# A change to a kernel

A Trainium2 kernel in raw Bass. Each change is traced through the code before it is run; then its result is given, and at the end why.

## The inputs

From the reference program:

~~~python
kernel_name = 'mk_macaron_d1_jaxref_r8_0c277a'
_drawn_inputs = setup_inputs
def setup_inputs(seed: int=0):
    np.random.seed(seed)
    _w = jnp.asarray
    def _L0_attn_setup():
        import jax, jax.numpy as jnp
        import numpy as np
        DIM_HEAD = 128
        HEADS = 16
        SCALE = DIM_HEAD ** (-0.5)
        def rotate_half(t):
            x1, x2 = jnp.split(t, 2, axis=-1)
            return jnp.concatenate((-x2, x1), axis=-1)
        def apply_rope(pos, t):
            return t * jnp.cos(pos) + rotate_half(t) * jnp.sin(pos)
        key = jax.random.key(seed)
        k0, k1, k2, k3 = jax.random.split(key, 4)
        b, n, dim = (2, 256, 256)
        inner = HEADS * DIM_HEAD
        return {'x': jax.random.normal(k0, (b, n, dim), jnp.float32), 'Wq': jax.random.normal(k1, (dim, inner), jnp.float32) * 0.02, 'Wkv': jax.random.normal(k2, (dim, 2 * DIM_HEAD), jnp.float32) * 0.02, 'Wout': jax.random.normal(k3, (inner, dim), jnp.float32) * 0.02}
    _L0_attn_in = _L0_attn_setup()
    def _L0_ffn_setup():
        import jax, jax.numpy as jnp
        import numpy as np
        B, S, H = (2, 256, 256)
        E, K, F = (32, 4, 176)
        FS = 704
        EPS = 1e-06
        CAP = 128
        key = jax.random.key(seed)
        ks = jax.random.split(key, 10)
        s = 0.02
        return {'hidden_states': jax.random.normal(ks[0], (B, S, H), jnp.float32), 'w_norm': 1.0 + 0.02 * jax.random.normal(ks[1], (H,), jnp.float32), 'w_router': s * jax.random.normal(ks[2], (H, E), jnp.float32), 'w_gate': s * jax.random.normal(ks[3], (E, H, F), jnp.float32), 'w_up': s * jax.random.normal(ks[4], (E, H, F), jnp.float32), 'w_down': s * jax.random.normal(ks[5], (E, F, H), jnp.float32), 'sw_gate': s * jax.random.normal(ks[6], (H, FS), jnp.float32), 'sw_up': s * jax.random.normal(ks[7], (H, FS), jnp.float32), 'sw_down': s * jax.random.normal(ks[8], (FS, H), jnp.float32), 'w_shared_gate': s * jax.random.normal(ks[9], (H, 1), jnp.float32)}
    _L0_ffn_in = _L0_ffn_setup()
    _d = {'L0_attn_x': _L0_attn_in['x'], 'L0_attn_Wq': _L0_attn_in['Wq'], 'L0_attn_Wkv': _L0_attn_in['Wkv'], 'L0_attn_Wout': _L0_attn_in['Wout'], 'L0_ffn_w_norm': _L0_ffn_in['w_norm'], 'L0_ffn_w_router': _L0_ffn_in['w_router'], 'L0_ffn_w_gate': _L0_ffn_in['w_gate'], 'L0_ffn_w_up': _L0_ffn_in['w_up'], 'L0_ffn_w_down': _L0_ffn_in['w_down'], 'L0_ffn_sw_gate': _L0_ffn_in['sw_gate'], 'L0_ffn_sw_up': _L0_ffn_in['sw_up'], 'L0_ffn_sw_down': _L0_ffn_in['sw_down'], 'L0_ffn_w_shared_gate': _L0_ffn_in['w_shared_gate']}
    _x0 = _d['L0_attn_x']
    _d['L0_attn_x'] = jax.random.normal(jax.random.fold_in(jax.random.key(seed), 1), (2, 1024, 256), dtype=_x0.dtype)
    del _x0
    return _d
def setup_inputs(seed=0):
    import zlib
    import numpy as np
    out = dict(_drawn_inputs(seed))
    spreads = {}
    factors = {'L0_attn_Wq': 8.0,
     'L0_attn_Wkv': 3.587,
     'L0_attn_Wout': 3.387,
     'L0_ffn_w_norm': 8.0,
     'L0_ffn_w_router': 8.0,
     'L0_ffn_w_gate': 8.0,
     'L0_ffn_w_up': 8.0,
     'L0_ffn_w_down': 8.0,
     'L0_ffn_sw_gate': 6.951,
     'L0_ffn_sw_up': 6.852,
     'L0_ffn_sw_down': 6.84,
     'L0_ffn_w_shared_gate': 8.0}
    for name, (base, spread) in spreads.items():
        noise = np.random.default_rng([zlib.crc32(name.encode()), seed]).standard_normal(out[name].shape)
        drawn = base * np.exp(spread * noise) if base else spread * noise
        out[name] = jnp.asarray(drawn.astype(out[name].dtype))
    for name, factor in factors.items():
        out[name] = (out[name] * factor).astype(out[name].dtype)
    return out
~~~

## The kernel

This version passes the check below. Parts that the changes do not touch are left out, as marked.

~~~python
from contextlib import ExitStack
import numpy as np
import concourse.bass as bass
from concourse import mybir
F32 = mybir.dt.float32
F32R = mybir.dt.float32r
F16 = mybir.dt.float16
BF16 = mybir.dt.bfloat16
U32 = mybir.dt.uint32
ALU = mybir.AluOpType
ACT = mybir.ActivationFunctionType
AX = mybir.AxisListType.X
P = 128
BATCH, SEQ, D = 2, 1024, 256
NT = BATCH * SEQ // P
DC = D // P
BLK = 4
# ... lines 18 to 24 stand in the diff
FS = 704
FT = -(-FS // P)
HEADS, DH = 16, 128
HG = 4
SCALE = DH ** -0.5
QT = SEQ // P
UNITS = QT * HEADS // HG
STEPS = (("turn", 0), ("scores", 0), ("project_queries",), ("project",), ("turn", 1), ("scores", 1), ("turn", 2),
         ("values", 0), ("turn", 3), ("scores", 2), ("turn_queries",), ("scores", 3), ("values", 1))
HALVES = 2
HALF = DH // 2
RING = HG + 2
# ... lines 37 to 45 left out
for _name, _n in (("ident", P), ("mask", P), ("before", P), ("cos", QT * HALF), ("sin", QT * HALF),
# ... lines 47 to 51 left out
def constants():
# ... lines 53 to 57 left out
    put("ident", np.eye(P))
# ... lines 59 to 90 left out
def ffn(nc, layer, env):
    ctx = ExitStack()
    def sb(name, shape, dt):
        return ctx.enter_context(nc.sbuf_tensor(f"{name}_{layer}", shape, dt))
    semaphores = []
    def sem(name):
        semaphores.append(nc.alloc_semaphore(name=f"{name}_{layer}"))
        return semaphores[-1]
    with ctx:
        x, const, bank = env["x"], env["const"], env["bank"]
        ident, ones_b, before_b = env["ident"], env["ones_b"], env["before_b"]
# ... lines 102 to 104 left out
        h = sb("h", [P, NT, D], F32)
        xT = [sb(f"xT{k}", [P, DC, NT * P], F32R) for k in range(2)]
        place = env["place"]
        GU, DOWN = 4 * DC * FE, 8 * D
        xTf = place[:, 2 * GU + DOWN:2 * GU + DOWN + DC * BLK * P].rearrange("p (c t) -> p c t", c=DC)
        xr = [sb(f"xr{k}", [P, BLK, D], F32) for k in range(2)]
# ... lines 111 to 127 left out
        idxf = sb("idxf", [P, NT, TOPK], F32)
        onehot = sb("onehot", [P, NT, TOPK, E], BF16)
# ... lines 130 to 132 left out
        wk = sb("wk", [P, NT, TOPK], F32)
        late = diff
        slot = sb("slot", [P, NT, E], F32)
        slotk = sb("slotk", [P, NT, TOPK], F32)
        slotu = sb("slotu", [P, NT * TOPK], U32)
# ... lines 138 to 142 left out
        picked = hot_b[:, :, :, :].rearrange("p t e b -> p (t e b)").bitcast(F32)\
            .rearrange("p (t k e) -> p t k e", t=NT, k=TOPK)
# ... lines 145 to 150 left out
        ws_gate = [sb(f"ws_gate{k}", [P, DC, FT * P], F32R) for k in range(2)]
        ws_up = [sb(f"ws_up{k}", [P, DC, FT * P], F32R) for k in range(2)]
        ws_down = [sb(f"ws_down{k}", [P, FT, D], F32R) for k in range(2)]
        s_gate = [sb(f"s_gate{k}", [P, SBT], F32) for k in range(2)]
        s_upc = [sb(f"s_upc{k}", [P, SBT], F32) for k in range(2)]
        s_val = [sb(f"s_val{k}", [P, SBT], F32) for k in range(2)]
        s_hid = [sb(f"s_hid{k}", [P, FT, SBT], F32R) for k in range(2)]
        s_sum = [sb(f"s_sum{k}", [P, D], F32) for k in range(2)]
        we_gu = [place[:, k * GU:(k + 1) * GU].rearrange("p (e c g f) -> p e c g f", e=2, c=DC, g=2) for k in range(2)]
        we_down = place[:, 2 * GU:2 * GU + DOWN].rearrange("p (k e c d) -> p k e c d", k=2, e=2, c=2)
        xe = [sb(f"xe{k}", [P, D], F32) for k in range(4)]
        xeT = [s_upc[k][:, :].rearrange("p (c t) -> p c t", c=DC) for k in range(2)]
        e_gate = [key[:, :, :].rearrange("p t e -> p (t e)")[:, k * FE:(k + 1) * FE] for k in range(2)]
        e_hid = [table_own[:, :, :, :].rearrange("p g e b -> p (g e b)")[:, k * FE:(k + 1) * FE] for k in range(2)]
        e_hidT = [s_sum[k][0:FH, :].rearrange("p (c t) -> p c t", c=2) for k in range(2)]
        ye = [hot_a[:, 4 * k:4 * k + 4, :, :].rearrange("p t e a -> p (t e a)").bitcast(F32) for k in range(4)]
        back = [xr[0][:, :, :], xr[1][:, :, :], xTf[:, :, :].rearrange("p c (a d) -> p (c a) d", d=D),
                onehot[:, :, :, :].rearrange("p t k e -> p (t k e)").bitcast(F32).rearrange("p (k d) -> p k d", k=TOPK)]
        raw_gate = we_gu[0][:, :, :, :, :].rearrange("p e c g f -> p (e c g f)").rearrange("p (c f) -> p c f", c=DC)
        raw_up = we_gu[1][:, :, :, :, :].rearrange("p e c g f -> p (e c g f)").rearrange("p (c f) -> p c f", c=DC)
        raw_down = we_down[:, :, :, :, :].rearrange("p k e c d -> p (k e c) d")[:, 0:FT, :]
        LAST = FS - (FT - 1) * P
# ... lines 173 to 175 left out
        names = ("moments mv_ready ve_ready rstd_ready msq_ready rrms_ready pool_own h_ready xr_ready xr_turned xTf_ready "
# ... lines 177 to 179 left out
                 "ws_in ws_zero ws_ready sg_done sg_act su_copied s_val_ready s_hi s_lo so_done so_copied so_used row_added back_used out_ready "
                 "xeT_turned xeT_ready gu_done e_act e_hid_ready e_hid_turned e_hidT_ready y_done ye_ready dve_own out_done").split()
        s = {n: sem(n) for n in names}
        xr_saved = [sem(f"xr_saved{k}") for k in range(2)]
        we_in = [sem(f"we_in{k}") for k in range(2)]
        xe_in = [sem(f"xe_in{k}") for k in range(4)]
        ye_out = [sem(f"ye_out{k}") for k in range(4)]
        back_in = [sem(f"back_in{k}") for k in range(4)]
        def load_pair(sp, pair, k):
            g = dram["w_gate"].rearrange("(n e) (c p) f -> n p e c f", e=2, p=P)
            u = dram["w_up"].rearrange("(n e) (c p) f -> n p e c f", e=2, p=P)
            d = dram["w_down"].rearrange("(n e) (c p) f -> n p e c f", e=2, p=FH)
            for q in range(2):
                sp.dma_start(we_gu[k][:, q, :, 0, :], g[one(pair), :, q].rearrange("n p c f -> (n p) c f")).then_inc(we_in[k], 16)
                sp.dma_start(we_gu[k][:, q, :, 1, :], u[one(pair), :, q].rearrange("n p c f -> (n p) c f")).then_inc(we_in[k], 16)
                sp.dma_start(we_down[0:FH, k, q], d[one(pair), :, q].rearrange("n p c f -> (n p) c f")).then_inc(we_in[k], 16)
        block = ctx.enter_context(nc.Block())
        @block.sync
        def _(sp):
            for k in range(4):
                sp.sem_inc(ye_out[k], 16)
            if layer == 0:
# ... lines 202 to 204 left out
            sp.dma_start(raw_down[:, 0:FT - 1, :], dram["sw_down"][0:(FT - 1) * P].rearrange("(c p) f -> p c f", p=P)).then_inc(s["ws_in"], 16)
            sp.dma_start(raw_down[0:LAST, FT - 1, :], dram["sw_down"][(FT - 1) * P:]).then_inc(s["ws_in"], 16)
# ... lines 207 to 217 left out
            def store_y(e, k):
                sp.wait_ge(s["ye_ready"], e + 3)
                sp.dma_start(y_rows[one(e)].rearrange("e c d -> (e c) d"), ye[k]).then_inc(ye_out[k], 16)
            with sp.Fori(0, E // 4 - 1) as it:
                for q in range(4):
                    store_y(it * 4 + q, q)
                    if q % 2:
                        sp.wait_ge(s["y_done"], it * 4 + q + 1)
                        load_pair(sp, it * 2 + q // 2 + 2, q // 2)
            for q in range(4):
                store_y(E - 4 + q, q)
            if layer == 0:
                sp.wait_ge(s["y_done"], E)
                sp.dma_start(env["raw_kv"], dram["Wkv"].rearrange("(c p) f -> p c f", p=P)).then_inc(env["kv_in"], 16)
                sp.dma_start(env["raw_q"], dram["Wq"].rearrange("(c p) f -> p c f", p=P)).then_inc(env["q_in"], 16)
            if layer == 1:
                out_rows = dram["out"].rearrange("(n p) d -> n p d", p=P)
                with sp.Fori(0, NT) as t:
                    sp.wait_ge(s["out_ready"], t + 1)
                    sp.dma_start(out_rows[one(t)].rearrange("n p d -> (n p) d"),
                                 x[:, one(t), :].rearrange("p n d -> p (n d)")).then_inc(s["out_done"], 16)
                sp.wait_ge(s["out_done"], 16 * NT)
            for k in range(4):
# ... lines 241 to 248 stand in the diff
                    nc.gpsimd.memset(w[k][:, :, FS:].bitcast(F32), 0.0).then_inc(s["ws_zero"], 1)
            for k in range(2):
                nc.gpsimd.memset(ws_down[k][:, FT - 1, :].bitcast(F32), 0.0).then_inc(s["ws_zero"], 1)
            pool.wait_ge(s["pool_own"], 1)
            order = [(0, 0), (0, 1), (1, 0), (0, 2), (1, 1), (0, 3), (1, 2), (1, 3)]
            for norm, blk in order:
                b = slice(blk * BLK, (blk + 1) * BLK)
                if norm == 0:
                    pool.wait_ge(s["ve_ready"], blk + 1)
                    nc.gpsimd.tensor_tensor(rstd[:, b], ve[:, b], half_p[:, b], ALU.pow).then_inc(s["rstd_ready"], 1)
# ... lines 259 to 264 stand in the diff
            pool.wait_ge(s["ws_zero"], 6)
# ... lines 266 to 272 stand in the diff
                for f in range(FT):
                    n = blk * FT + f
                    pool.wait_ge(s["su_copied"], n + 1)
                    nc.gpsimd.tensor_tensor(s_val[n % 2][:, :], s_gate[n % 2][:, :], s_upc[n % 2][:, :], ALU.mult).then_inc(s["s_val_ready"], 1)
                    pool.wait_ge(s["s_hi"], n + 1)
                    nc.gpsimd.tensor_tensor(s_hid[1][:, f, :], s_val[n % 2][:, :], s_hid[0][:, f, :].bitcast(F32),
                                            ALU.subtract).then_inc(s["s_lo"], 1)
            def early_sum(blk):
                for q in range(SBT // P):
                    t = blk * (SBT // P) + q
                    pool.wait_ge(s["so_copied"], t + 1)
                    nc.gpsimd.tensor_tensor(h[:, t, :], h[:, t, :], s_sum[t % 2][:, :], ALU.add).then_inc(s["so_used"], 1)
            for blk in range(EARLY):
# ... lines 286 to 288 left out
            early_sum(EARLY - 1)
# ... lines 290 to 292 left out
            for e in range(E):
                k = e % 4
                if e >= 4:
                    pool.wait_ge(s["xeT_turned"], e - 3)
                nc.gpsimd.indirect_dma_start(xe[k][:, :], None, xr_dram[:, :],
                                             bass.IndirectOffsetOnAxis(source[:, e:e + 1], 0)).then_inc(xe_in[k], 16)
            for k in range(4):
                pool.wait_ge(ye_out[k], 16 * E // 4 + 16)
            pool.wait_ge(s["slots_ready"], 1)
            for t in range(NT):
                k = t % 4
                if t >= 4:
                    pool.wait_ge(s["back_used"], t - 3)
                for j in range(TOPK):
                    n = t * TOPK + j
# ... lines 308 to 311 left out
        def _(act):
            act.sem_inc(s["xeT_ready"], 2)
            act.sem_inc(s["e_hidT_ready"], 2)
# ... lines 315 to 321 left out
            def turned_rows(blk):
# ... lines 323 to 326 left out
                for c in range(DC):
                    act.wait_ge(s["xr_turned"], DC * blk + c + 1)
                    nc.scalar.copy(xTf[:, c, :], bank(c)).then_inc(s["xTf_ready"], 1)
                for c in range(DC):
                    nc.scalar.copy(xT[0][:, c, b], bank(c)).then_inc(s["xT_hi"], 1)
                act.wait_ge(s["rT_done"], blk + 1)
                nc.scalar.copy(logitsT[blk % 2][:, :], bank(6)[0:E + 1, :]).then_inc(s["rT_copied"], 1)
# ... lines 334 to 344 left out
            nc.scalar.activation(wk[:, :, :], val8[:, :, 0:TOPK], ACT.Exp).then_inc(s["exps_ready"], 1)
            def shared_gates(blk):
                for f in range(FT):
                    n = blk * FT + f
                    gu = bank(2 + n % 4).rearrange("p (g t) -> p g t", g=2)
                    act.wait_ge(s["sg_done"], n + 1)
                    if n >= 2:
                        act.wait_ge(s["s_val_ready"], n - 1)
                    nc.scalar.activation(s_gate[n % 2][:, :], gu[:, 0, :], ACT.Silu).then_inc(s["sg_act"], 1)
                    if blk < EARLY:
                        nc.scalar.copy(s_upc[n % 2][:, :], gu[:, 1, :]).then_inc(s["su_copied"], 1)
                    act.wait_ge(s["s_val_ready"], n + 1)
                    if f == 0 and blk:
                        act.wait_ge(s["so_done"], blk * (SBT // P))
                    nc.scalar.copy(s_hid[0][:, f, :], s_val[n % 2][:, :]).then_inc(s["s_hi"], 1)
            def early_out(blk):
                for q in range(SBT // P):
                    t = blk * (SBT // P) + q
                    act.wait_ge(s["so_done"], t + 1)
                    act.wait_ge(s["sig_ready"], 1)
                    if t >= 2:
                        act.wait_ge(s["so_used"], t - 1)
                    nc.scalar.activation(s_sum[t % 2][:, :], bank(6 + t % 2)[:, 0:D], ACT.Copy,
                                         scale=sig[:, t:t + 1]).then_inc(s["so_copied"], 1)
# ... lines 369 to 386 stand in the diff
        def _(dve):
            own = Chain(dve, s["dve_own"])
            link = own.link
            dve.sem_inc(s["e_hid_ready"], 2)
            dve.sem_inc(s["ye_ready"], 2)
            def moments(blk):
                b = slice(blk * BLK, (blk + 1) * BLK)
                if layer == 0:
                    dve.wait_ge(env["x_in"][blk], 16)
                    for t in range(blk * BLK, (blk + 1) * BLK):
                        ins = nc.vector.bn_stats(stats[:, t, :], x[:, t, :])
                    link(ins)
# ... lines 399 to 402 left out
            def mean_squares(blk):
                b = slice(blk * BLK, (blk + 1) * BLK)
                dve.wait_ge(s["rstd_ready"], blk + 1)
                link(nc.vector.tensor_tensor(msq[:, b], mv[:, b, 1], rstd[:, b], ALU.mult))
                nc.vector.scalar_tensor_tensor(shift[:, b], mv[:, b, 0], -1.0, rstd[:, b], ALU.mult, ALU.mult)
                link(nc.vector.tensor_tensor(msq[:, b], msq[:, b], rstd[:, b], ALU.mult))
                nc.vector.tensor_scalar(msq[:, b], msq[:, b], RMS_EPS, None, ALU.add).then_inc(s["msq_ready"], 1)
            def rows(blk):
                dve.wait_ge(s["rrms_ready"], blk + 1)
                if layer == 0 and blk == 0:
# ... lines 413 to 416 left out
                for q in range(BLK):
                    t = blk * BLK + q
                    dve.wait_ge(s["h_ready"], t + 1)
                    nc.vector.scalar_tensor_tensor(xr[blk % 2][:, q, :], h[:, t, :], rrms[:, t:t + 1], w_norm[:, :],
                                                   ALU.mult, ALU.mult).then_inc(s["xr_ready"], 1)
            def turned(blk):
                b = slice(blk * BLK * P, (blk + 1) * BLK * P)
                for c in range(DC):
                    dve.wait_ge(s["xT_hi"], DC * blk + c + 1)
                    nc.vector.tensor_tensor(xT[1][:, c, b], xTf[:, c, :], xT[0][:, c, b].bitcast(F32),
                                            ALU.subtract).then_inc(s["xT_lo"], 1)
# ... lines 428 to 448 left out
            nc.vector.tensor_tensor(diff[:, :, :], logits[:, :, 0:E], top[:, :].unsqueeze(2).to_broadcast([P, NT, E]),
                                    ALU.subtract).then_inc(s["diff_ready"], 1)
# ... lines 451 to 459 left out
            link(nc.vector.tensor_copy(idxf[:, :, :], idx8[:, :, 0:TOPK]))
            link(nc.vector.tensor_tensor(onehot[:, :, :, :], col("expert").unsqueeze(1).unsqueeze(1).to_broadcast([P, NT, TOPK, E]),
                                         idxf[:, :, :].unsqueeze(3).to_broadcast([P, NT, TOPK, E]), ALU.is_equal))
# ... lines 463 to 469 left out
            link(nc.vector.tensor_tensor(wk[:, :, :], wk[:, :, :], den[:, :].unsqueeze(2).to_broadcast([P, NT, TOPK]), ALU.mult))
# ... lines 471 to 475 left out
            link(nc.vector.tensor_scalar(late[:, :, :], pos, float(CAP), FAR, ALU.is_ge, ALU.mult))
            link(nc.vector.tensor_tensor(late[:, :, :], pos, late[:, :, :], ALU.add))
            link(nc.vector.scalar_tensor_tensor(key[:, :, :], chosen[:, :, :], -FAR, late[:, :, :], ALU.mult, ALU.add))
            link(nc.vector.tensor_scalar(key[:, :, :], key[:, :, :], FAR, 1024.0, ALU.add, ALU.min))
            link(nc.vector.tensor_scalar(row_a[:, :, :], key[:, :, :], 1.0 / BS, -0.46875, ALU.mult, ALU.add))
            link(nc.vector.tensor_scalar(row_a[:, :, :], row_a[:, :, :], MAGIC, -MAGIC, ALU.add, ALU.add))
            link(nc.vector.tensor_copy(row_ah[:, :, :], row_a[:, :, :]))
            link(nc.vector.scalar_tensor_tensor(row_bh[:, :, :], row_a[:, :, :], -float(BS), key[:, :, :], ALU.mult, ALU.add))
            for g in range(2):
# ... lines 485 to 489 left out
                link(nc.vector.tensor_tensor(hot_a[:, :, :, :], hot_a[:, :, :, :],
                                             token_h[:, :].unsqueeze(2).unsqueeze(2).to_broadcast([P, NT, EG, AS]), ALU.mult))
# ... lines 492 to 496 left out
            link(nc.vector.tensor_tensor(table_own[:, :, :, :], tab,
                                         col("own").unsqueeze(1).unsqueeze(3).to_broadcast([P, 2, EG, BS]), ALU.mult))
            nc.vector.reduce_sum(table[:, :, :], table_own[:, :, :, :].rearrange("p g e b -> p g b e"), axis=AX).then_inc(s["table_ready"], 1)
            dve.wait_ge(s["tableT_done"], 1)
            for g in range(2):
                nc.vector.tensor_copy(tableT[:, :, g * EG:(g + 1) * EG],
                                      bank(1)[0:BS, g * P:(g + 1) * P].rearrange("b (e a) -> b a e", e=EG)).then_inc(s["tableT_ready"], 1)
            link(nc.vector.tensor_tensor(slot[:, :, :], late[:, :, :],
                                         col("first_slot").unsqueeze(1).to_broadcast([P, NT, E]), ALU.add))
            link(nc.vector.tensor_tensor(picked, onehot[:, :, :, :],
                                         slot[:, :, :].unsqueeze(2).to_broadcast([P, NT, TOPK, E]), ALU.mult))
# ... lines 508 to 535 stand in the diff
                    dve.wait_ge(back_in[t % 4], 16 * TOPK * (t // 4 + 1))
                else:
                    dve.wait_ge(s["row_added"], n - t)
                ins = nc.vector.scalar_tensor_tensor(h[:, t, :], back[t % 4][:, j, :], wk[:, t, j:j + 1], h[:, t, :], ALU.mult, ALU.add)
                ins.then_inc(s["row_added" if j < TOPK - 1 else "back_used"], 1)
            def close(t):
                nc.vector.scalar_tensor_tensor(x[:, t, :], h[:, t, :], 0.5, x[:, t, :], ALU.mult, ALU.add).then_inc(s["out_ready"], 1)
            def moments_of(t, closed):
                if layer == 0:
                    dve.wait_ge(s["out_ready"], closed)
                    nc.vector.bn_stats(stats[:, t, :], x[:, t, :])
            dve.wait_ge(s["so_used"], EARLY * (SBT // P))
            n, closed, summed = -LAG, 0, EARLY * (SBT // P)
            def step():
                nonlocal n
                if 0 <= n < NT * TOPK:
                    combine(n)
                n += 1
            def close_all():
                nonlocal closed
                first = closed
                while closed < summed and (closed + 1) * TOPK <= n:
                    dve.wait_ge(s["back_used"], closed + 1)
                    close(closed)
                    closed += 1
                for t in range(first, closed):
                    moments_of(t, t + 1)
            for blk in range(EARLY, SB):
                for f in range(FT):
                    m = blk * FT + f
                    dve.wait_ge(s["sg_act"], m + 1)
                    nc.vector.tensor_tensor(s_val[m % 2][:, :], bank(2 + m % 4)[:, SBT:2 * SBT], s_gate[m % 2][:, :],
                                            ALU.mult).then_inc(s["s_val_ready"], 1)
                    step()
                    dve.wait_ge(s["s_hi"], m + 1)
# ... lines 571 to 580 stand in the diff
                                                   ALU.mult, ALU.add).then_inc(s["so_used"], 1)
                summed += SBT // P
                dve.wait_ge(s["so_used"], summed)
                step()
                step()
                close_all()
            while closed < NT:
                step()
                close_all()
        @block.tensor
# ... lines 591 to 597 stand in the diff
                    pe.wait_ge(s["xT_hi"], DC * blk)
                for c in range(DC):
                    for q in range(BLK):
                        ins = nc.tensor.transpose(bank(c)[:, q * P:(q + 1) * P], xr[blk % 2][:, q, c * P:(c + 1) * P], ident)
                    ins.then_inc(s["xr_turned"], 1)
                pe.wait_ge(s["xTf_ready"], DC * (blk + 1))
                if blk:
                    pe.wait_ge(s["rT_copied"], blk)
                for c in range(DC):
                    ins = nc.tensor.matmul(bank(6)[0:E + 1, :], w_route[:, c, :], xTf[:, c, :], start=c == 0, stop=c == DC - 1)
                ins.then_inc(s["rT_done"], 1)
                pe.wait_ge(s["rT_copied"], blk + 1)
                if blk:
                    pe.wait_ge(s["r_copied"], blk)
                for q in range(BLK):
                    ins = nc.tensor.transpose(bank(7)[:, q * (E + 1):(q + 1) * (E + 1)], logitsT[blk % 2][:, q * P:(q + 1) * P],
                                              ident[0:E + 1, 0:E + 1])
                ins.then_inc(s["r_done"], 1)
            def shared_in(blk):
                b = slice(blk * SBT, (blk + 1) * SBT)
                pe.wait_ge(s["xT_lo"], DC * (blk * SBT // (BLK * P) + 1))
                for f in range(FT):
                    n = blk * FT + f
                    ft = slice(f * P, (f + 1) * P)
                    if n >= 4:
                        pe.wait_ge(s["s_val_ready"], n - 3)
                        if blk <= EARLY:
                            pe.wait_ge(s["su_copied"], min(n - 3, EARLY * FT))
                    for g, w in enumerate((ws_gate, ws_up)):
                        for c in range(DC):
                            ins = split_matmul(nc, bank(2 + n % 4)[:, g * SBT:(g + 1) * SBT],
                                               (w[0][:, c, ft], w[1][:, c, ft]), (xT[0][:, c, b], xT[1][:, c, b]), c == 0, c == DC - 1)
                    ins.then_inc(s["sg_done"], 1)
            def shared_down(blk):
                pe.wait_ge(s["s_lo"], FT * (blk + 1))
                for q in range(SBT // P):
                    t = blk * (SBT // P) + q
                    if t >= 2:
                        pe.wait_ge(s["so_used"], t - 1)
                    r = slice(q * P, (q + 1) * P)
                    for f in range(FT):
                        ins = split_matmul(nc, bank(6 + t % 2)[:, 0:D], (s_hid[0][:, f, r], s_hid[1][:, f, r]),
                                           (ws_down[0][:, f, :], ws_down[1][:, f, :]), f == 0, f == FT - 1)
                    ins.then_inc(s["so_done"], 1)
            pe.wait_ge(s["ws_ready"], 4)
# ... lines 643 to 648 stand in the diff
                ins = nc.tensor.matmul(bank(0)[:, (t + 1) * E:], ones_b, chosen[:, t:t + 1, :].to_broadcast([P, NT - 1 - t, E]),
                                       start=False, stop=t == NT - 2)
            ins.then_inc(s["pos_done"], 1)
            shared_down(0)
            shared_in(1)
            for g in range(2):
                pe.wait_ge(s["hots_ready"], g + 1)
                for t in range(NT):
                    ins = nc.tensor.matmul(bank(1)[:, g * EG * BS:(g + 1) * EG * BS], hot_a[:, t, :, :], hot_b[:, t, :, :],
                                           start=t == 0, stop=t == NT - 1)
                ins.then_inc(s["table_done"], 1)
                if g == 0:
                    shared_down(1)
            pe.wait_ge(s["table_ready"], 1)
            for g in range(2):
                ins = nc.tensor.transpose(bank(1)[0:BS, g * P:(g + 1) * P], table[:, g, :], ident)
            ins.then_inc(s["tableT_done"], 1)
            for blk in range(2, EARLY):
                shared_in(blk)
# ... lines 668 to 716 stand in the diff
                shared_in(blk)
                shared_down(blk)
    return semaphores
def attention(nc, env):
    ctx = ExitStack()
    def sb(name, shape, dt):
        return ctx.enter_context(nc.sbuf_tensor(f"a_{name}", shape, dt))
    def two(name, shape):
        return [sb(f"{name}_{part}", shape, F32R) for part in ("hi", "lo")]
    with ctx:
        x, const, bank, dram = env["x"], env["const"], env["bank"], env["dram"]
        ident, ident_b, mask_b = env["ident"], env["ident_b"], env["mask_b"]
# ... lines 729 to 734 left out
        w_out = two("w_out", [P, HEADS, D])
# ... lines 736 to 760 left out
        def raw_out(k, heads):
            n = heads.stop - heads.start
            return probs[:, k, 2 * P:2 * P + n * D].rearrange("p (h f) -> p h f", h=n)
# ... lines 764 to 791 left out
        def _(pool):
# ... lines 793 to 797 left out
            for c in range(DC):
                pool.wait_ge(s["w_hi"], c + 1)
                nc.gpsimd.tensor_tensor(w_q[1][:, c, :], env["raw_q"][:, c, :], w_q[0][:, c, :].bitcast(F32), ALU.subtract).then_inc(s["w_lo"], 1)
            pool.wait_ge(s["out_in"], 16 * len(out_slots))
            for k, heads in out_slots:
                nc.gpsimd.tensor_scalar(w_out[0][:, heads, :], raw_out(k, heads), 1.0, 1.0, ALU.mult, ALU.mult).then_inc(s["out_hi"], 1)
            for k, heads in out_slots:
                pool.wait_ge(s["out_hi"], k + 1)
                nc.gpsimd.tensor_tensor(w_out[1][:, heads, :], raw_out(k, heads), w_out[0][:, heads, :].bitcast(F32),
                                        ALU.subtract).then_inc(s["out_split"], 1)
            for b in range(BATCH):
# ... lines 809 to 814 left out
                for u in range(UNITS):
                    keys = (u // HG + 1) * P
                    for j in range(HG):
# ... lines 818 to 822 left out
                        nc.gpsimd.tensor_scalar(probs[:, k, 0:keys], probs[:, k, 0:keys], weight[:, k:k + 1], 1.0,
                                                ALU.mult, ALU.mult).then_inc(s["probs_ready"], 1)
        @block.scalar
        def _(act):
            act.sem_inc(s["pT_hi"], 1)
            for c in range(DC):
                act.wait_ge(env["q_in"], 16)
                nc.scalar.copy(w_q[0][:, c, :], env["raw_q"][:, c, :]).then_inc(s["w_hi"], 1)
            with act.Fori(0, BATCH) as b:
                def turned_keys(i):
                    act.wait_ge(s["k_turned"], b * QT + (i + 1))
                    nc.scalar.copy(kT[0][:, i * P:(i + 1) * P], bank(i % 2)[:, 0:P]).then_inc(s["kT_hi"], 1)
                for i in range(QT):
                    act.wait_ge(s["xn_turned"], b * QT + (i + 1))
                    nc.scalar.copy(xnT[0][:, :, i * P:(i + 1) * P], bank(4 + i % 2)[:, 0:DC * P].rearrange("p (c t) -> p c t", c=DC))\
                        .then_inc(s["xnT_hi"], 1)
                    if i >= 1:
                        act.wait_ge(s["kv_done"], b * QT + i)
                        nc.scalar.copy(v[0][:, i - 1, :], bank(7 - i % 2)[:, DH:2 * DH]).then_inc(s["v_hi"], 1)
# ... lines 842 to 844 left out
                nc.scalar.copy(v[0][:, QT - 1, :], bank(7)[:, DH:2 * DH]).then_inc(s["v_hi"], 1)
                turned_keys(QT - 2)
                turned_keys(QT - 1)
                def queries(u):
                    act.wait_ge(s["q_turned"], b * UNITS + (u + 1))
                    nc.scalar.copy(qT[u % 2][0][:, :, :], bank(6).rearrange("p (h t) -> p h t", h=HG)).then_inc(s["qT_hi"], 1)
                def turned_probs(u, j):
                    i, n = u // HG, u * HG + j
                    for g in range(group_count(i)):
# ... lines 854 to 856 left out
                        nc.scalar.copy(pT[0][:, 4 * g:4 * g + m, j, :],
# ... lines 858 to 869 left out
                def half_values(u, half):
                    act.wait_ge(s["o_done"], b * UNITS * HALVES + (u * HALVES + half + 1))
                    nc.scalar.copy(oT[0][:, heads_of(half), :], values_bank(half)).then_inc(s["oT_hi"], 1)
                queries(0)
                for u in range(UNITS + 1):
                    for step in STEPS:
                        if step[0] == "turn" and u:
# ... lines 877 to 884 left out
        def _(dve):
# ... lines 886 to 895 left out
            nc.vector.tensor_tensor(w_kv[1][:, :, :], env["raw_kv"], w_kv[0][:, :, :].bitcast(F32), ALU.subtract).then_inc(s["kv_split"], 1)
            dve.wait_ge(s["rstd_ready"], 1)
            link(nc.vector.scalar_tensor_tensor(shift[:, :], mv[:, :, 0], -1.0, rstd[:, :], ALU.mult, ALU.mult))
            with dve.Fori(0, BATCH) as b:
                def rows(i):
                    return x[:, one(b * QT + i), :].rearrange("p n d -> p (n d)")
                def low(out, src, high):
                    return nc.vector.tensor_tensor(out, src, high.bitcast(F32), ALU.subtract)
                def parts(src, a_cos, a_sin, i, heads, cos, scale):
# ... lines 905 to 908 left out
                    nc.vector.tensor_tensor(a_cos.rearrange("p h (s d) -> p h s d", s=2), q, c, ALU.mult)
                    nc.vector.scalar_tensor_tensor(a_sin[:, :, 0:HALF], q[:, :, 1, :], -scale, d, ALU.mult, ALU.mult)
                    return nc.vector.scalar_tensor_tensor(a_sin[:, :, HALF:DH], q[:, :, 0, :], scale, d, ALU.mult, ALU.mult)
# ... lines 912 to 931 left out
                def normal_rows(i):
                    if i >= 2:
                        dve.wait_ge(s["xn_turned"], b * QT + (i - 1))
                    nc.vector.tensor_scalar(xn[i % 2][:, :], rows(i), rstd[:, one(b * QT + i)], shift[:, one(b * QT + i)],
                                            ALU.mult, ALU.add).then_inc(s["xn_ready"], 1)
# ... lines 937 to 972 left out
                def add_to_x(u):
                    dve.wait_ge(s["a_done"], b * UNITS + (u + 1))
                    nc.vector.tensor_tensor(rows(u // HG), bank(7)[:, 0:D], rows(u // HG), ALU.add).then_inc(s["x_ready"], 1)
# ... lines 976 to 983 left out
                for u in range(UNITS + 1):
                    for step in STEPS:
                        if step[0] == "turn" and u:
# ... lines 987 to 1001 left out
        def _(pe):
            with pe.Fori(0, BATCH) as b:
# ... lines 1004 to 1015 left out
                def turn_keys(i):
# ... lines 1017 to 1019 left out
                    nc.tensor.transpose(bank(i % 2)[:, 0:P], k_rot[i % 2][:, :], ident).then_inc(s["k_turned"], 1)
                for i in range(QT):
# ... lines 1022 to 1024 left out
                    for c in range(DC):
                        ins = nc.tensor.transpose(bank(4 + i % 2)[:, c * P:(c + 1) * P], xn[i % 2][:, c * P:(c + 1) * P], ident)
# ... lines 1027 to 1045 left out
                def turn_queries(u):
                    pe.wait_ge(s["q_rotated"], b * UNITS + (u + 2))
                    for j in range(HG):
                        ins = nc.tensor.transpose(bank(6)[:, j * P:(j + 1) * P], q_rot[:, j, :], ident)
# ... lines 1050 to 1064 left out
                def turn_probs(u, j):
                    i, n = u // HG, u * HG + j
                    pe.wait_ge(s["probs_ready"], b * NH + (n + 1))
                    for g in range(group_count(i)):
# ... lines 1069 to 1071 left out
                        for m in range(4 * g, min(4 * g + 4, i + 1)):
                            ins = nc.tensor.transpose(bank(4 + at % 2)[:, (m - 4 * g) * P:(m - 4 * g + 1) * P],
                                                      probs[:, n % RING, m * P:(m + 1) * P], ident)
# ... lines 1075 to 1086 left out
                def project(u):
# ... lines 1088 to 1090 left out
                    for j in range(HG):
                        hd = u % HG * HG + j
                        ins = split_matmul(nc, bank(7)[:, 0:D], (oT[0][:, j, :], oT[1][:, j, :]),
# ... lines 1094 to 1098 left out
                for u in range(UNITS + 1):
                    for step in STEPS:
                        if step[0] == "turn" and u:
# ... lines 1102 to 1113 left out
def load_all(sp, env):
    dram = env["dram"]
    rows = dram["x"].rearrange("(n t p) d -> n p t d", p=P, t=BLK)
    for blk in range(NB):
        sp.dma_start(env["x"][:, blk * BLK:(blk + 1) * BLK, :], rows[blk]).then_inc(env["x_in"][blk], 16)
    for dst, src in (
        (env["const"][:, :], dram["const"]),
        (env["w_norm"][:, :], dram["w_norm"].rearrange("(o d) -> o d", o=1).to_broadcast([P, D])),
# ... lines 1122 to 1125 left out
def make_tables(nc, pool, env):
    nc.gpsimd.memset(env["ones_b"], 1.0).then_inc(env["tables_ready"], 1)
    pool.wait_ge(env["w_in"], 16 * W_LOADS)
    for dst, src in (("before_b", "before"), ("ident_b", "ident"), ("mask_b", "mask")):
        at, n = CONST[src]
        nc.gpsimd.tensor_copy(env[dst], env["const"][:, at:at + n]).then_inc(env["tables_ready"], 1)
def macaron(nc, dram):
    with ExitStack() as ctx:
# ... lines 1134 to 1137 left out
        env = {
            "dram": dram,
            "x": sb("x", [P, NT, D]),
# ... lines 1141 to 1143 left out
            "ident": const[:, 0:P],
            "stats": sb("stats", [P, NT, 6]),
            "place": sb("place", [P, RING * SEQ]),
            "w_norm": sb("w_norm", [P, D]),
            "w_route": sb("w_route", [P, DC, E + 1]),
            "xr_dram": nc.dram_tensor("xr_rows", [NT * P, D], F32, kind="Internal").ap(),
            "y_dram": nc.dram_tensor("expert_rows", [E * CAP, D], F32, kind="Internal").ap(),
            "x_in": [ctx.enter_context(nc.semaphore(f"x_in{k}")) for k in range(NB)],
        }
        for n in ("w_in", "tables_ready", "kv_in", "q_in"):
            env[n] = ctx.enter_context(nc.semaphore(n))
# ... lines 1155 to 1164 left out
def kernel(**inputs):
# ... lines 1166 to 1169 left out
    arrays["in_attn_x"] = arrays["in_attn_x"].reshape(BATCH * SEQ, D)
# ... lines 1171 to 1174 left out
    dram["out"] = nc.dram_tensor("out", (BATCH * SEQ, D), F32, kind="ExternalOutput").ap()
    macaron(nc, dram)
    r = run_bass_kernel_spmd(nc, [arrays], core_ids=[0])
    return r.results[0]["out"].reshape(BATCH, SEQ, D)
~~~

## The check

Each version is built for the chip and then run in the instruction-level simulator with its race detector on. The run must end, and the outputs must be finite and agree with the reference within bounds. A version can fail by a data race, a semaphore race, a deadlock, NaN or inf, wrong values, a read of memory that it has not written, or a refusal by the build. The simulator fills memory that was never written with NaN and refuses most reads of bytes that still belong to an earlier tile. The race detector takes semaphore waits and drains, with what follows from them, as order. Queue order serves between TensorE's matmuls and transposes, except in the row-tile case below; on another engine it does not order a compute instruction's write after an earlier compute instruction's read, whatever the distance. It also counts as data races, when nothing orders them, two engines on one PSUM bank and 32-partition quadrant, reads included; two matmuls from different row tiles of one tiling mode into one bank and quadrant; and two Pool instructions in which different Q7 cores both read or both write the same 16 partitions, the cores being counted from each operand's start partition. A wait on an engine's compute instruction covers its earlier compute instructions. Most reads of SBUF or PSUM bytes last written under another tensor's name are refused, padding included.

## Change 1, to the kernel above

~~~diff
--- before.py
+++ after.py
@@ -18,7 +18,7 @@
 NB = NT // BLK
 SBT = 256
 SB = NT * P // SBT
-EARLY = 3
+EARLY = 2
 LAG = 8
 E, TOPK, FE, CAP = 32, 4, 176, 128
 FH = FE // 2
@@ -241,8 +241,6 @@
                 sp.wait_ge(ye_out[k], 16 * E // 4 + 16)
         @block.gpsimd
         def _(pool):
-            if layer == 0:
-                make_tables(nc, pool, env)
             nc.gpsimd.memset(half_p[:, :], -0.5).then_inc(s["pool_own"], 1)
             for w in (ws_gate, ws_up):
                 for k in range(2):
@@ -259,6 +257,8 @@
                 else:
                     pool.wait_ge(s["msq_ready"], blk + 1)
                     nc.gpsimd.tensor_tensor(rrms[:, b], msq[:, b], half_p[:, b], ALU.pow).then_inc(s["rrms_ready"], 1)
+            if layer == 0:
+                make_tables(nc, pool, env)
             pool.wait_ge(s["ws_in"], 16 * 4)
             parts = ((ws_gate, raw_gate, slice(0, P), slice(0, DC), slice(0, FS)), (ws_up, raw_up, slice(0, P), slice(0, DC), slice(0, FS)),
                      (ws_down, raw_down, slice(0, P), slice(0, FT - 1), slice(0, D)), (ws_down, raw_down, slice(0, LAST), slice(FT - 1, FT), slice(0, D)))
@@ -266,7 +266,7 @@
             for n, (w, raw, p, c, f) in enumerate(parts):
                 if n:
                     pool.wait_ge(s["ws_ready"], n)
-                nc.gpsimd.tensor_copy(w[0][p, c, f], raw[p, c, f]).then_inc(s["pool_own"], 1)
+                nc.gpsimd.tensor_scalar(w[0][p, c, f], raw[p, c, f], 1.0, 1.0, ALU.mult, ALU.mult).then_inc(s["pool_own"], 1)
                 pool.wait_ge(s["pool_own"], n + 2)
                 nc.gpsimd.tensor_tensor(w[1][p, c, f], raw[p, c, f], w[0][p, c, f].bitcast(F32), ALU.subtract).then_inc(s["ws_ready"], 1)
             def early_hidden(blk):
@@ -369,18 +369,22 @@
             for blk in range(EARLY):
                 shared_gates(blk)
                 early_out(blk)
-            with act.Fori(0, E // 4) as it:
-                def turned_expert(q):
-                    act.wait_ge(s["xeT_turned"], it * 4 + q + 1)
-                    nc.scalar.copy(xeT[q % 2][:, :, :], bank(q % 2)[:, 0:DC * P].rearrange("p (c t) -> p c t", c=DC)).then_inc(s["xeT_ready"], 1)
-                turned_expert(0)
+            def turned_expert(it, q):
+                act.wait_ge(s["xeT_turned"], it * 4 + q + 1)
+                nc.scalar.copy(xeT[q % 2][:, :, :], bank(q % 2)[:, 0:DC * P].rearrange("p (c t) -> p c t", c=DC)).then_inc(s["xeT_ready"], 1)
+            def four_experts(it, last):
                 for q in range(4):
-                    if q < 3:
-                        turned_expert(q + 1)
                     act.wait_ge(s["gu_done"], it * 4 + q + 1)
                     nc.scalar.activation(e_gate[q % 2][:, :], bank(2 + q % 2)[:, 0:FE], ACT.Silu).then_inc(s["e_act"], 1)
+                    if not last or q < 2:
+                        turned_expert(it, q + 2)
                     act.wait_ge(s["e_hid_turned"], it * 4 + q + 1)
                     nc.scalar.copy(e_hidT[q % 2][:, :, :], bank(6 + q % 2)[0:FH, 0:2 * P].rearrange("p (c t) -> p c t", c=2)).then_inc(s["e_hidT_ready"], 1)
+            turned_expert(0, 0)
+            turned_expert(0, 1)
+            with act.Fori(0, E // 4 - 1) as it:
+                four_experts(it, False)
+            four_experts(E // 4 - 1, True)
             for blk in range(EARLY, SB):
                 shared_gates(blk)
         @block.vector
@@ -508,28 +512,22 @@
             link(nc.vector.reduce_sum(slotk[:, :, :], picked, axis=AX))
             nc.vector.tensor_copy(slotu[:, :].rearrange("p (t k) -> p t k", k=TOPK), slotk[:, :, :]).then_inc(s["slots_ready"], 1)
             link(nc.vector.scalar_tensor_tensor(wk[:, :, :], slotk[:, :, :], float(E * CAP), wk[:, :, :], ALU.is_lt, ALU.mult))
-            with dve.Fori(0, E // 4) as it:
-                def rows_out(q):
-                    e = it * 4 + q
-                    dve.wait_ge(s["y_done"], e + 1)
-                    dve.wait_ge(ye_out[q], it * 16 + 16)
-                    nc.vector.tensor_copy(ye[q], bank(4 + q % 2)[:, 0:D]).then_inc(s["ye_ready"], 1)
+            def rows_out(e, q):
+                dve.wait_ge(s["y_done"], e + 1)
+                dve.wait_ge(ye_out[q], (e - q) // 4 * 16 + 16)
+                nc.vector.tensor_copy(ye[q], bank(4 + q % 2)[:, 0:D]).then_inc(s["ye_ready"], 1)
+            def four_experts(it, first):
                 for q in range(4):
                     e = it * 4 + q
                     dve.wait_ge(s["e_act"], e + 1)
                     nc.vector.tensor_tensor(e_hid[q % 2][:, :], bank(2 + q % 2)[:, FE:2 * FE], e_gate[q % 2][:, :],
                                             ALU.mult).then_inc(s["e_hid_ready"], 1)
-                    if q:
-                        rows_out(q - 1)
-                rows_out(3)
-            def late_hidden(blk, f):
-                n = blk * FT + f
-                dve.wait_ge(s["sg_act"], n + 1)
-                nc.vector.tensor_tensor(s_val[n % 2][:, :], bank(2 + n % 4)[:, SBT:2 * SBT], s_gate[n % 2][:, :],
-                                        ALU.mult).then_inc(s["s_val_ready"], 1)
-                dve.wait_ge(s["s_hi"], n + 1)
-                nc.vector.tensor_tensor(s_hid[1][:, f, :], s_val[n % 2][:, :], s_hid[0][:, f, :].bitcast(F32),
-                                        ALU.subtract).then_inc(s["s_lo"], 1)
+                    if not first or q:
+                        rows_out(e - 1, (q - 1) % 4)
+            four_experts(0, True)
+            with dve.Fori(1, E // 4) as it:
+                four_experts(it, False)
+            rows_out(E - 1, 3)
             def combine(n):
                 t, j = divmod(n, TOPK)
                 if j == 0:
@@ -571,10 +569,11 @@
                     nc.vector.tensor_tensor(s_hid[1][:, f, :], s_val[m % 2][:, :], s_hid[0][:, f, :].bitcast(F32),
                                             ALU.subtract).then_inc(s["s_lo"], 1)
                     step()
-                if n >= TOPK:
-                    dve.wait_ge(s["back_used"], n // TOPK)
-                if n > 0:
-                    dve.wait_ge(s["row_added"], n - n // TOPK)
+                added = min(n, NT * TOPK)
+                if added >= TOPK:
+                    dve.wait_ge(s["back_used"], added // TOPK)
+                if added > 0:
+                    dve.wait_ge(s["row_added"], added - added // TOPK)
                 for t in range(summed, summed + SBT // P):
                     dve.wait_ge(s["so_done"], t + 1)
                     nc.vector.scalar_tensor_tensor(h[:, t, :], bank(6 + t % 2)[:, 0:D], sig[:, t:t + 1], h[:, t, :],
@@ -591,7 +590,6 @@
         def _(pe):
             if layer == 0:
                 pe.wait_ge(env["w_in"], 16 * W_LOADS)
-                pe.wait_ge(env["tables_ready"], 4)
             for blk in range(NB):
                 pe.wait_ge(s["xr_ready"], BLK * (blk + 1))
                 if blk:
@@ -643,6 +641,8 @@
             pe.wait_ge(s["ws_zero"], 6)
             pe.wait_ge(s["r_copied"], NB)
             shared_in(0)
+            if layer == 0:
+                pe.wait_ge(env["tables_ready"], 4)
             pe.wait_ge(s["chosen_ready"], 1)
             nc.tensor.matmul(bank(0), before_b, chosen[:, :, :], start=True, stop=False)
             for t in range(NT - 1):
@@ -668,49 +668,52 @@
                 shared_down(blk)
             pe.wait_ge(s["tableT_ready"], 2)
             pe.wait_ge(s["so_used"], EARLY * (SBT // P))
-            with pe.Fori(0, E // 4) as it:
-                def turn(q):
-                    e = it * 4 + q
-                    pe.wait_ge(xe_in[q], it * 16 + 16)
-                    pe.wait_ge(s["xeT_ready"], e + 1)
-                    for c in range(DC):
-                        ins = nc.tensor.transpose(bank(q % 2)[:, c * P:(c + 1) * P], xe[q][:, c * P:(c + 1) * P], ident)
-                    ins.then_inc(s["xeT_turned"], 1)
-                def gate_up(q):
-                    e = it * 4 + q
-                    if q % 2 == 0:
-                        pe.wait_ge(we_in[q // 2], it * 96 + 96)
-                    pe.wait_ge(s["xeT_ready"], e + 3)
-                    pe.wait_ge(s["e_hid_ready"], e + 1)
-                    for c in range(DC):
-                        ins = nc.tensor.matmul(bank(2 + q % 2)[:, 0:2 * FE], xeT[q % 2][:, c, :], we_gu[q // 2][:, q % 2, c, :, :],
-                                               start=c == 0, stop=c == DC - 1)
-                    ins.then_inc(s["gu_done"], 1)
-                def turn_hidden(q):
-                    e = it * 4 + q
-                    pe.wait_ge(s["e_hid_ready"], e + 3)
-                    pe.wait_ge(s["e_hidT_ready"], e + 1)
-                    for f in range(2):
-                        ins = nc.tensor.transpose(bank(6 + q % 2)[0:FH, f * P:(f + 1) * P], e_hid[q % 2][:, f * FH:(f + 1) * FH], ident)
-                    ins.then_inc(s["e_hid_turned"], 1)
-                def down(q):
-                    e = it * 4 + q
-                    pe.wait_ge(s["e_hidT_ready"], e + 3)
-                    pe.wait_ge(s["ye_ready"], e + 1)
-                    for f in range(2):
-                        ins = nc.tensor.matmul(bank(4 + q % 2)[:, 0:D], e_hidT[q % 2][:, f, :], we_down[0:FH, q // 2, q % 2, f, :],
-                                               start=f == 0, stop=f == 1)
-                    ins.then_inc(s["y_done"], 1)
-                turn(0)
-                turn(1)
+            def turn(it, q):
+                e = it * 4 + q
+                pe.wait_ge(xe_in[q % 4], it * 16 + 16 * (q // 4 + 1))
+                pe.wait_ge(s["xeT_ready"], e + 1)
+                for c in range(DC):
+                    ins = nc.tensor.transpose(bank(q % 2)[:, c * P:(c + 1) * P], xe[q % 4][:, c * P:(c + 1) * P], ident)
+                ins.then_inc(s["xeT_turned"], 1)
+            def gate_up(it, q):
+                e = it * 4 + q
+                if q % 2 == 0:
+                    pe.wait_ge(we_in[q // 2], it * 96 + 96)
+                pe.wait_ge(s["xeT_ready"], e + 3)
+                pe.wait_ge(s["e_hid_ready"], e + 1)
+                for c in range(DC):
+                    ins = nc.tensor.matmul(bank(2 + q % 2)[:, 0:2 * FE], xeT[q % 2][:, c, :], we_gu[q // 2][:, q % 2, c, :, :],
+                                           start=c == 0, stop=c == DC - 1)
+                ins.then_inc(s["gu_done"], 1)
+            def turn_hidden(it, q):
+                e = it * 4 + q
+                pe.wait_ge(s["e_hid_ready"], e + 3)
+                pe.wait_ge(s["e_hidT_ready"], e + 1)
+                for f in range(2):
+                    ins = nc.tensor.transpose(bank(6 + q % 2)[0:FH, f * P:(f + 1) * P], e_hid[q % 2][:, f * FH:(f + 1) * FH], ident)
+                ins.then_inc(s["e_hid_turned"], 1)
+            def down(e, q):
+                pe.wait_ge(s["e_hidT_ready"], e + 3)
+                pe.wait_ge(s["ye_ready"], e + 1)
+                for f in range(2):
+                    ins = nc.tensor.matmul(bank(4 + q % 2)[:, 0:D], e_hidT[q % 2][:, f, :], we_down[0:FH, q // 2, q % 2, f, :],
+                                           start=f == 0, stop=f == 1)
+                ins.then_inc(s["y_done"], 1)
+            def four_experts(it, first=False, last=False):
                 for q in range(4):
-                    gate_up(q)
-                    if q:
-                        down(q - 1)
-                    if q < 2:
-                        turn(q + 2)
-                    turn_hidden(q)
-                down(3)
+                    gate_up(it, q)
+                    if not first or q:
+                        down(it * 4 + q - 1, (q - 1) % 4)
+                    if not last or q < 2:
+                        turn(it, q + 2)
+                    turn_hidden(it, q)
+            turn(0, 0)
+            turn(0, 1)
+            four_experts(0, first=True)
+            with pe.Fori(1, E // 4 - 1) as it:
+                four_experts(it)
+            four_experts(E // 4 - 1, last=True)
+            down(E - 1, 3)
             pe.wait_ge(s["ye_ready"], E + 2)
             pe.wait_ge(s["e_hidT_ready"], E + 2)
             for blk in range(EARLY, SB):
~~~

### Trace

1. The hunks, in the diff's order.
- `EARLY` 3 to 2: the shared-expert blocks split by `EARLY` (s_val, s_hid, s_sum, banks 2 to 7, so_used).
- `make_tables` moves on the Pool queue from first to after the norm loop.
- The weight high part: `tensor_copy` becomes `tensor_scalar` by 1.0 twice, into F32R `w[0]`.
- ACT experts: `turned_expert` now runs two ahead and follows the Silu; the last trip is peeled.
- DVE experts: `rows_out` runs one expert behind across trips; the first trip is peeled; `late_hidden` is dropped.
- DVE late loop: waits clamp with `added`.
- PE: the wait on `tables_ready` moves to before the `before_b` matmul.
- PE experts: one pipeline across trips; first and last are peeled.

2. `EARLY = 2` on PE. FT = 6, SB = 8. `range(2, EARLY)` is empty, while shared_in/down of 0 and 1 are explicit. The wait before the experts is so_used >= 4, and Pool's early sums for t = 0..3 give 4. Pool's loop body over `range(EARLY)` is left out; its closing `early_sum(EARLY - 1)` is early_sum(1), t = 2, 3. In shared_in(2), n = 12..17: s_val_ready >= n - 3 = 9..14 and su_copied >= min(n - 3, 12). ACT copies up-halves only for `blk < EARLY`, 12 in all, so the wait is reachable. For n = 16 the bank's last reader is DVE at unit 12, and s_val_ready 13 covers it.

3. Does the first late unit meet an early buffer? DVE at m = 12 writes s_val[0], last used at unit 10. DVE first waited so_used >= 4, which follows shared_down(1), which waited s_lo 12; s_lo follows s_hi. `s_hid[1]` is written after s_hi 13, and ACT waited so_done 4 at f = 0. Closed by those waits.

4. Late DVE counts. n starts at -8; each block makes 14 steps, so six blocks end at n = 76, above NT * TOPK = 64. Block 2: 12 steps leave n = 4; waits are back_used 1 and row_added 3. Combines 0..3 give three row_added and one back_used. Block 5: the inner steps leave n = 46; waits are back_used 11 and row_added 35; t = 11 has j = 0, 1 done, so 33 + 2 = 35. Here t = 10, 11 are combined before their shared sum, yet both are additions to `h[:, t, :]`, and the waits order them. Combines 46 and 47 follow `dve.wait_ge(s["so_used"], summed)`. Block 7: n reaches 74 before the sum; unclamped the wait would be back_used 18 against a total of 16. `added = min(n, NT * TOPK)` gives 16 and 48, exactly the totals. `close_all` requires `closed < summed`, and ends at 16.

5. Tables. Who reads `ones_b` and `before_b` earliest on PE? The norm loop on PE uses `ident`, a slice of const, and `w_route`; `pe.wait_ge(env["w_in"], 16 * W_LOADS)` remains. The first `before_b` matmul now directly follows the wait for 4 table increments (memset plus three copies). Can that wait form a cycle? Pool reaches make_tables after rrms of the last block, which needs only norm work; PE's path to there needs xr_ready and copies, none from the tables. shared_in(0) is preceded by ws_ready 4, which Pool issues after make_tables. Some ACT and DVE preamble lines are left out, so a reader there cannot be excluded; no printed line has one.

6. Pool `tensor_scalar`. Input F32 in SBUF, output F32R in SBUF, constants 1.0: the attention part uses the same form for `w_out[0]`, and multiplication by 1 changes no value. The pool_own counts are unchanged: half_p gives 1, then copy n gives n + 2. The subtraction still waits on it.

7. PE first trips. xeT_ready, e_hid_ready, e_hidT_ready and ye_ready each start at 2. turn(0,0) and turn(0,1) need xeT_ready 1 and 2. gate_up(0) needs 3: ACT's copy of expert 0. turn(2) needs 3, so bank 0 has been read. turn_hidden(0) needs e_hid_ready 3. At q = 1, gate_up(1) needs xeT_ready 4, given by the second prologue copy. down(0) needs e_hidT_ready 3. gate_up(2) needs xeT_ready 5: ACT copies expert 2 after Silu(0), before its wait on e_hid_turned 1. PE had turned 2 before turn_hidden(0). No cycle.

8. Middle and last trips. For it = 3, q = 2: turn(3, 4) is e = 16, on xe[0], wait 3 * 16 + 32 = 80, the fifth gather into slot 0. Pool's gather of 16 waits xeT_turned 13, expert 12 turned. Turns total 2 + 7 * 4 + 2 = 32; ACT copies likewise 2 + 28 + 2. Downs: 3 in the first trip, 28 in the rest, and down(31).

9. Is xeT overwritten too soon? ACT writes expert e + 2 into xeT[e % 2] after `act.wait_ge(s["gu_done"], it * 4 + q + 1)`, so gate_up(e) has read it. e_gate[e % 2] is rewritten after gu_done e + 1, and gate_up(e) waited e_hid_ready e + 1, meaning DVE finished e - 2. e_hidT[e % 2] is rewritten after e_hid_turned e + 1; down(e - 2) precedes turn_hidden(e) on PE and MATMULs complete in program order per the Trainium skill's TensorE page. Closed.

10. DVE rows. At e = 4 the loop calls `rows_out(e - 1, 3)`: y_done 4, ye_out[3] >= (3 - 3) // 4 * 16 + 16 = 16, the seed. For register `it`, q = 0: (4it - 4) // 4 * 16 + 16 = 16it, right and never negative, since the loop starts at 1. q = 2: e - 1 = 4it + 1, k = 1, giving 16it + 16. The last, rows_out(31, 3), waits 128: seed plus seven stores. Banks 4 + k % 2 match down. The `// 4` falls on a loop-register expression; whether the builder lowers it is not visible in the printed lines.

11. Does the weight reload cycle? SP issues store_y(3) after ye_ready 6, thus rows_out(3), which DVE now does after e_hid(4). e_hid(4) needs gate_up(4) on we_gu[0], whose pair 2 was loaded after y_done 2 and store_y(1), before store_y(3). Pair 3 is then loaded, and gate_up(6) waits we_in[1] 192. No cycle. Loading we_gu[1] follows y_done 4, after gate_up(3); the we_down half follows down(3).

12. Leaving the experts: PE waits ye_ready 34 and e_hidT_ready 34, so banks 2 to 7 are read before shared_in(2) writes. xeT and e_hidT share s_upc and s_sum; ACT's first xeT copy follows a turn that PE issued after so_used 4, when Pool's reads of both were over.

13. Forecast. No printed line gives a race, a cycle or a wrong index. The riskiest new access is ACT's earlier overwrite of xeT for expert e + 2, closed by the gu_done wait just before it. What remains is the register `// 4` and an unseen early reader of the tables. A pass is expected.

Verdict before the run: it passes the check (chance of passing: 83 in 100).

### Result

The version passed the check.

## Why change 1 passed

A near version deadlocked:

~~~text
DeadlockException: Deadlock detected!
simulate(): machine quiescent with 5 timeline(s) still parked — deadlock:
  The program has branches, so an instruction said to be still to come may never run.
  Core 0: DVE is stuck at I-1734 (EventSemaphore, just before kernel.py:578): back_used_0 (Sem152) is 16 and must be >= 18. Everything found on this core that adds to it has run; DVE I-1711 (TensorScalarPtr, kernel.py:537) is the last in program order.
[cut]
~~~

From that version to this one:

~~~diff
--- before.py
+++ after.py
@@ -570,8 +570,9 @@
                                             ALU.subtract).then_inc(s["s_lo"], 1)
                     step()
-                if n >= TOPK:
-                    dve.wait_ge(s["back_used"], n // TOPK)
-                if n > 0:
-                    dve.wait_ge(s["row_added"], n - n // TOPK)
+                added = min(n, NT * TOPK)
+                if added >= TOPK:
+                    dve.wait_ge(s["back_used"], added // TOPK)
+                if added > 0:
+                    dve.wait_ge(s["row_added"], added - added // TOPK)
                 for t in range(summed, summed + SBT // P):
                     dve.wait_ge(s["so_done"], t + 1)
~~~

The easiest place to break is the DVE late loop. Setting `EARLY = 2` leaves six late blocks, each with 12 calls of `step()` (FT = 6, two per f) plus two more. `n` starts at `-LAG` = -8 and keeps growing past the last combine, because `step()` always does `n += 1`. Before the sums it is 4, 18, 32, 46, 60 and, in the last block, 74.

`combine` runs only for `0 <= n < NT * TOPK`, 64 calls in all, so `back_used` ends at 16 and `row_added` at 48. `added = min(n, NT * TOPK)` makes the last waits exactly 16 and 48, which the combines already issued supply.

The near version waited `n // TOPK` = 74 // 4 = 18. Its message shows DVE stuck with `back_used_0` at 16, needing 18, and everything that adds to it already run. With `EARLY = 3` the last block reached only n = 60, so the unclamped lines asked for 15 and 45 and were safe.

The rule, from the code and the message, is that a wait may not exceed the increments its semaphore ever receives. The expert pipelines hold as well: 32 turns, 32 copies and 32 downs match their waits.

On a chip. No chip run of this version is shown, and a pass in the simulator leaves that open.

The trace in hindsight. The forecast was right. Step 4 decided it: its run of `n` to 74, the unclamped 18 against 16, and the clamped 16 and 48 all recount correctly, and the near version's message shows the same 18 and 16.

Step 5 has one false phrase: the `before_b` matmul "now directly follows the wait for 4 table increments". `pe.wait_ge(s["chosen_ready"], 1)` stands between them; the order claimed still holds.

The pass settles two open doubts for this run: the register `// 4` in `rows_out` from step 10, and an unseen early reader of the tables from step 5. Both rested on left-out lines or unseen builder behaviour, as did Pool's early loop body in step 2.

To carry over. When a change adds trips to a software-pipelined loop whose step counter outruns the real work, compute the counter at the last trip and compare each wait derived from it with the total increments that the guarded work supplies.
